# A change to a kernel

A Trainium2 kernel in raw Bass. Each change is traced through the code before it is run; then its result is given, and at the end why.

## The inputs

From the reference program:

~~~python
kernel_name = 'mk_gnn_ffn_d4_gnn_r32_06ce2b'
~~~

The reference program's inputs, by name, type and shape:

~~~text
x: float32 [3125, 256]
src: int32 [50000]
dst: int32 [50000]
edge_attr_50: float32 [50000, 50]
edge_type_8: int32 [50000]
edge_weight: float32 [50000]
node_vec: float32 [3125]
L0_gnn_weight: float32 [8, 8192]
L0_ffn_gate_w: float32 [256, 16]
L0_ffn_gate_b: float32 [16]
L0_ffn_w1: float32 [16, 256, 512]
L0_ffn_b1: float32 [16, 512]
L0_ffn_w2: float32 [16, 512, 256]
L0_ffn_b2: float32 [16, 256]
L0_ffn_gamma: float32 [256]
L0_ffn_beta: float32 [256]
L1_gnn_gat_w: float32 [256, 256]
L1_gnn_gat_a_src: float32 [4, 64]
L1_gnn_gat_a_tgt: float32 [4, 64]
L1_gnn_gat_b: float32 [256]
L1_gnn_ln_local_g: float32 [256]
L1_gnn_ln_local_b: float32 [256]
L1_gnn_ln_global_g: float32 [256]
L1_gnn_ln_global_b: float32 [256]
L1_gnn_ln2_g: float32 [256]
L1_gnn_ln2_b: float32 [256]
L1_gnn_in_proj_w: float32 [512, 256]
L1_gnn_conv_w: float32 [256, 4]
L1_gnn_conv_b: float32 [256]
L1_gnn_x_proj_w: float32 [48, 256]
L1_gnn_dt_proj_w: float32 [256, 16]
L1_gnn_dt_proj_b: float32 [256]
L1_gnn_A_log: float32 [256, 16]
L1_gnn_D_param: float32 [256]
L1_gnn_out_proj_w: float32 [256, 256]
L1_gnn_wl: float32 [256, 256]
L1_gnn_wg: float32 [256, 256]
L1_gnn_ff1_w: float32 [512, 256]
L1_gnn_ff1_b: float32 [512]
L1_gnn_ff2_w: float32 [256, 512]
L1_gnn_ff2_b: float32 [256]
L1_ffn_W_gat: float32 [256, 16]
L1_ffn_att_src: float32 [4, 4]
L1_ffn_att_dst: float32 [4, 4]
L1_ffn_b_gat: float32 [16]
L1_ffn_ln_gamma: float32 [16]
L1_ffn_ln_beta: float32 [16]
L1_ffn_W1: float32 [4, 256, 512]
L1_ffn_b1: float32 [4, 512]
L1_ffn_W2: float32 [4, 512, 256]
L1_ffn_b2: float32 [4, 256]
L1_ffn_edge_index: int32 [2, 32768]
L2_gnn_W: float32 [8, 256, 32]
L2_gnn_a: float32 [8, 64]
L2_ffn_gate_w: float32 [256, 8]
L2_ffn_gate_b: float32 [8]
L2_ffn_w1: float32 [8, 256, 1024]
L2_ffn_b1: float32 [8, 1024]
L2_ffn_w2: float32 [8, 1024, 256]
L2_ffn_b2: float32 [8, 256]
L3_gnn_mlp_w1: float32 [50, 256]
L3_gnn_mlp_b1: float32 [256]
L3_gnn_mlp_w2: float32 [256, 256]
L3_gnn_mlp_b2: float32 [256]
L3_gnn_lin1_w: float32 [256, 256]
L3_gnn_lin2_w: float32 [256, 256]
L3_gnn_lin2_b: float32 [256]
L3_gnn_lin_w: float32 [256, 256]
L3_gnn_lin_b: float32 [256]
L3_ffn_router_w1: float32 [256, 128]
L3_ffn_router_b1: float32 [128]
L3_ffn_router_w2: float32 [128, 6]
L3_ffn_router_b2: float32 [6]
L3_ffn_expert_w1: float32 [6, 256, 256]
L3_ffn_expert_b1: float32 [6, 256]
L3_ffn_expert_w2: float32 [6, 256, 256]
L3_ffn_expert_b2: float32 [6, 256]
L3_ffn_expert_w3: float32 [6, 256, 256]
L3_ffn_expert_b3: float32 [6, 256]
~~~

## The kernel

This version passes the check below. Parts that the changes do not touch are left out, as marked.

~~~python
import math
from contextlib import ExitStack
import numpy as np
import concourse.bass as bass
from concourse import mybir
ALU = mybir.AluOpType
ACT = mybir.ActivationFunctionType
AX_X = mybir.AxisListType.X
F32 = mybir.dt.float32
I32 = mybir.dt.int32
BF16 = mybir.dt.bfloat16
RMAX = bass.bass_isa.ReduceOp.max
ds = bass.ds
N, D, E = 3125, 256, 50000
P = 125
# ... lines 16 to 44 left out
    def sb(self, name, shape, dt=F32):
        self.k.uid += 1
        return self.ctx.enter_context(self.nc.sbuf_tensor(f"{name}_{self.k.uid}", shape, dt))
    def ps(self, name, shape, dt=F32):
        self.k.uid += 1
        return self.ctx.enter_context(self.nc.psum_tensor(f"{name}_{self.k.uid}", shape, dt))
# ... lines 51 to 68 left out
def split_index(nc, c, node, tile_of, lo, whole, size=P):
# ... lines 70 to 79 left out
        made, loaded = s.sem("made"), s.sem("loaded")
# ... lines 81 to 99 left out
KC = ECP // 4
def sort_edges(k, cols, edge, edge_w, small, fld, slot_i):
    nc = k.nc
    with stage(k) as s:
        dst_f, t_of, lo, whole = (s.sb(n, [128, ECP]) for n in ("dst_f", "t_of", "lo", "whole"))
# ... lines 105 to 107 left out
        tri, before, ones = s.sb("tri", [128, 128], BF16), s.sb("before", [KC, 4, EC], BF16), s.sb("ones_b", [128, 128], BF16)
        tot, wide = s.sb("tot", [KC, NT, 4], BF16), s.sb("wide", [KC, 3, 4, 128], BF16)
        cnt, part, nb, end, base, one = (s.sb(n, [128, NT]) for n in ("cnt", "part", "nb", "end", "base", "one"))
# ... lines 111 to 117 left out
        ps, ps_pos, ps_s = s.ps("ps", [P, 4, 512]), s.ps("ps_pos", [128, 2, 512]), s.ps("ps_s", [128, 512])
# ... lines 119 to 281 left out
        ps = s.ps("turned", [128, 4, 512])
# ... lines 283 to 315 left out
def make_records(k, fld, slot_i, attr_t, m_w1, m_b1, m_w2, m_b2, noise):
# ... lines 317 to 319 left out
    with stage(k) as s:
        attr = s.sb("attr", [K1, R, GE])
        hid, hs = s.sb("hid", [128, 2, 2, GE]), s.sb("hs", [128, 2, 2, GE])
# ... lines 323 to 325 left out
        w2, b2 = s.sb("w2", [128, 2, D]), s.sb("b2", [128, D])
        ps_h, ps_f = s.ps("ps_h", [128, 2, 2, 512]), s.ps("ps_f", [128, 2, G, D])
# ... lines 328 to 428 left out
        self.n_in, self.attr, self.w1, self.b1, self.w2, self.b2 = n_in, attr, w1, b1, w2, b2
# ... lines 430 to 439 left out
        ps = s.ps("ps", [P, G, 512])
# ... lines 441 to 458 left out
            both = s.sb("both", [128, G, H2])
# ... lines 460 to 671 left out
def attention_and_inputs(k, table, idx, acc, heads, vt, xn_d, cols, u, w_in, conv_w, conv_b, x_proj, dt_w, dt_b):
# ... lines 673 to 688 left out
    with stage(k) as s:
# ... lines 690 to 692 left out
        both = s.sb("both", [128, G, H2])
# ... lines 694 to 698 left out
        ps, ps_b, ps_v, weight = s.ps("ps", [P, 3, 512]), s.ps("ps_b", [128, G * 128]), s.ps("ps_v", [128, 512]), s.ps("weight", [128, G, heads])
# ... lines 700 to 704 left out
        loaded, made, in_mm, in_read, chain, convd, acted, exps, squared, used, summed = (
            s.sem(n) for n in ("loaded", "made", "in_mm", "in_read", "chain", "convd", "acted", "exps", "squared", "used", "summed"))
# ... lines 707 to 977 left out
def first_of_max(nc, dve, c, score, best, onehot, ramp, tmp, pick):
    L = score.shape[-1]
    wide = lambda a: a.unsqueeze(2).to_broadcast([P, NT, L])
# ... lines 981 to 985 left out
def gates(k, cols, gate, n_exp, w, bias, mode, router=None, scores=None, choice=None, also=()):
    nc = k.nc
    L = n_exp
    with stage(k) as s:
# ... lines 990 to 992 left out
        m1, m2, pick, w1, w2 = (s.sb(n, [P, NT]) for n in ("m1", "m2", "pick", "w1", "w2"))
        w_sb, b_sb = s.sb("w", [128, 2, L]), s.sb("b", [P, L])
        ps = s.ps("ps", [P, 512])
# ... lines 996 to 1001 left out
        with s.block() as block:
# ... lines 1003 to 1058 left out
            def _(dve):
                c = Chain(dve, chain)
                wide = lambda a: a.unsqueeze(2).to_broadcast([P, NT, L])
# ... lines 1062 to 1101 left out
def front(k, rows, cols, tokens_d, n_exp, w, bias, mode, choice, router=None, also=(), kept=()):
    nc = k.nc
    L = n_exp
    STEP = 5
    GROUPS = NT // STEP
    with stage(k) as s:
        sb3 = lambda n: s.sb(n, [P, NT, L])
        lg, tmp, oh1, oh2, rest, ramp = (sb3(n) for n in ("lg", "tmp", "oh1", "oh2", "rest", "ramp"))
        m1, m2, pick, w1, w2 = (s.sb(n, [P, NT]) for n in ("m1", "m2", "pick", "w1", "w2"))
# ... lines 1111 to 1113 left out
        ps_t, ps = s.ps("ps_t", [128, 4, 512]), s.ps("ps", [P, 512])
# ... lines 1115 to 1123 left out
        span = lambda g: slice(g * STEP, (g + 1) * STEP)
        with s.block() as block:
# ... lines 1126 to 1218 left out
            def _(dve):
                c = Chain(dve, chain)
                wide = lambda a: a.unsqueeze(2).to_broadcast([P, NT, L])
                def measure(g):
                    for t in range(g * STEP, (g + 1) * STEP):
                        c.step(nc.vector.bn_stats(stats[:, t, :], k.x[:, t, :]))
                    c.wait()
                    for t in range(g * STEP, (g + 1) * STEP):
                        c.step(nc.vector.bn_aggr(mv[:, t, :], stats[:, t, :]))
                    c.wait()
                    nc.vector.tensor_scalar(veps[:, span(g)], mv[:, span(g), 1], EPS, None, ALU.add).then_inc(var, 1)
# ... lines 1230 to 1274 left out
def route(k, choice, slot_i, block_i, token_i, to_i, n_exp, chosen, blocks, cut, capacity=None, loads=()):
    nc = k.nc
    L = n_exp
    LN, BR = cut.lanes, cut.rows
# ... lines 1279 to 1281 left out
    with stage(k) as s:
# ... lines 1283 to 1285 left out
        earlier = s.sb("earlier", [P, L, NT])
# ... lines 1287 to 1301 left out
        made, chain, summed, mm, marked, found, halved, places = (s.sem(n) for n in ("made", "chain", "summed", "mm", "marked", "found", "halved", "places"))
# ... lines 1303 to 1410 left out
def fetch_pairs(k, table, wt, rows, norm=None, out=None, sort=False):
    nc = k.nc
    STEP, R = 5, 4
    GROUPS = NT // STEP
    answers = table.rearrange("(q t p) f -> p q t f", q=2, p=P)
    with stage(k) as s:
# ... lines 1417 to 1419 left out
        span = lambda g: slice(g * STEP, (g + 1) * STEP)
        base = rows if norm else k.x
# ... lines 1422 to 1426 left out
            g_sb = s.sb("gamma", [P, D])
            g_in, var, sd, shifted, normed = (s.sem(n) for n in ("g_in", "var", "sd", "shifted", "normed"))
        with s.block() as block:
# ... lines 1430 to 1463 left out
            def _(dve):
                c = Chain(dve, chain)
                def weigh(g):
                    for q in range(2):
                        n = 2 * g + q
                        dve.wait_ge(got_in[n % R], 32 * (n // R + 1))
                        for t in range(g * STEP, (g + 1) * STEP):
                            if q:
                                dve.wait_ge(used, 2 * STEP * g + t % STEP + 1)
                            nc.vector.scalar_tensor_tensor(base[:, t, :], got[:, n % R, t % STEP, :], wt[:, q, t:t + 1], base[:, t, :], ALU.mult, ALU.add).then_inc(used, 1)
                    dve.wait_ge(used, 2 * STEP * (g + 1))
                def measure(g):
                    for t in range(g * STEP, (g + 1) * STEP):
                        c.step(nc.vector.bn_stats(stats[:, t, :], rows[:, t, :]))
                    c.wait()
                    for t in range(g * STEP, (g + 1) * STEP):
                        c.step(nc.vector.bn_aggr(mv[:, t, :], stats[:, t, :]))
                    c.wait()
                    nc.vector.tensor_scalar(veps[:, span(g)], mv[:, span(g), 1], EPS, None, ALU.add).then_inc(var, 1)
                def shifts(g):
                    dve.wait_ge(sd, g + 1)
                    c.link(nc.vector.reciprocal(rstd[:, span(g)], veps[:, span(g)]))
                    nc.vector.scalar_tensor_tensor(shift[:, span(g)], mv[:, span(g), 0], -1.0, rstd[:, span(g)], ALU.mult, ALU.mult).then_inc(shifted, 1)
# ... lines 1487 to 1501 left out
def fetch_rows(k, table, slot_i, wt, chosen, rows, norm=None, clean=None, out=None):
    nc = k.nc
    RING, STEP = 10, 5
    GROUPS = NT // STEP
    BIG = 3.4028234e38
    with stage(k) as s:
# ... lines 1508 to 1510 left out
        span = lambda g: slice(g * STEP, (g + 1) * STEP)
# ... lines 1512 to 1514 left out
            g_sb, b_sb = s.sb("gamma", [P, D]), s.sb("beta", [P, D])
# ... lines 1516 to 1518 left out
        with s.block() as block:
# ... lines 1520 to 1527 left out
            def _(sp):
                if norm:
                    sp.dma_start(b_sb[:], norm[1].partition_broadcast(P)).then_inc(g_in, 16)
                    sp.dma_start(g_sb[:], norm[0].partition_broadcast(P)).then_inc(g_in, 16)
# ... lines 1532 to 1547 left out
            def _(dve):
# ... lines 1549 to 1563 left out
                def measure(g):
                    for t in range(g * STEP, (g + 1) * STEP):
                        c.step(nc.vector.bn_stats(stats[:, t, :], rows[:, t, :]))
                    c.wait()
                    for t in range(g * STEP, (g + 1) * STEP):
                        c.step(nc.vector.bn_aggr(mv[:, t, :], stats[:, t, :]))
                    c.wait()
                    nc.vector.tensor_scalar(veps[:, span(g)], mv[:, span(g), 1], EPS, None, ALU.add).then_inc(var, 1)
                def shifts(g):
                    dve.wait_ge(sd, g + 1)
                    c.link(nc.vector.reciprocal(rstd[:, span(g)], veps[:, span(g)]))
                    nc.vector.scalar_tensor_tensor(shift[:, span(g)], mv[:, span(g), 0], -1.0, rstd[:, span(g)], ALU.mult, ALU.mult).then_inc(shifted, 1)
                def add(g):
                    wide = lambda a: a[:].unsqueeze(1).to_broadcast([P, STEP, D])
# ... lines 1578 to 1624 left out
def block_experts(k, table, token_i, result, block_i, x, blocks, cut, sort=False, shift=None, to_i=None, held=None, ahead=None):
    nc = k.nc
    FC = x.f // 128
    FM = 2 if x.wm is not None else 0
    TB, LN, BR = cut.tiles, cut.lanes, cut.rows
# ... lines 1630 to 1645 left out
    with stage(k) as s:
# ... lines 1647 to 1650 left out
        hid = s.sb("hid", [128, 2, FC, BR])
# ... lines 1652 to 1654 left out
        ps_t, ps_h, ps_o = s.ps("ps_t", [128, 2, 512]), s.ps("ps_h", [128, 4, 512]), s.ps("ps_o", [LN, 2, 512])
# ... lines 1656 to 1659 left out
        b2_in, t_mm, t_ev, h_mm, h_sb, o_mm, o_done, made = (s.sem(n) for n in ("b2_in", "t_mm", "t_ev", "h_mm", "h_sb", "o_mm", "o_done", "made"))
# ... lines 1661 to 1670 left out
        with s.block() as block:
            @block.sync
            def _(sp):
                sp.dma_start(b2[:], x.b2.partition_broadcast(LN)).then_inc(b2_in, 16)
# ... lines 1675 to 1691 left out
            def _(pe):
# ... lines 1693 to 1712 left out
                def middle(n):
                    pe.wait_ge(h_sb, fill["up", n, FC - 1] + 1)
# ... lines 1715 to 1720 left out
                def down(n):
# ... lines 1722 to 1727 left out
                    last, count = (mid, FM) if FM else (hid, FC)
                    for t in range(TB):
# ... lines 1730 to 1732 left out
                        for c in range(count):
                            ins = nc.tensor.matmul(ps_o[:, m % 2, 0:D], last[:, n % 2, c, t * LN:(t + 1) * LN], weights(c), start=c == 0, stop=c == count - 1)
                        ins.then_inc(o_mm, 1)
# ... lines 1736 to 1749 left out
            def _(act):
                def up(n):
                    act.wait_ge(w_in[load_of(n) % R], 16 * (load_of(n) // R + 1))
                    for f in range(FC):
                        at = fill["up", n, f]
                        act.wait_ge(h_mm, at + 1)
                        nc.scalar.activation(hid[:, n % 2, f, :], ps_h[:, at % 4, 0:BR], x.func, bias=part(n, x.at_b1 + f, 1)).then_inc(h_sb, 1)
                def middle(n):
                    for f in range(FM):
                        at = fill["mid", n, f]
                        act.wait_ge(h_mm, at + 1)
                        nc.scalar.activation(mid[:, n % 2, f, :], ps_h[:, at % 4, 0:BR], x.func, bias=part(n, x.at_bm + f, 1)).then_inc(h_sb, 1)
                up(0)
                if sort:
                    act.dma_start(keys[:], k.keys_d.partition_broadcast(P)).then_inc(keys_in, 16)
                if shift is not None:
                    act.dma_start(shift_sb[:], shift.partition_broadcast(P)).then_inc(shift_in, 16)
# ... lines 1767 to 1772 left out
            def _(dve):
                if cleared:
                    nc.vector.memset(zero[:], 0.0).then_inc(made, 1)
                def columns(n):
                    dve.wait_ge(t_mm, n + 1)
                    nc.vector.tensor_copy(xT[:, n % 2, :, :], ps_t[:, n % 2, 0:2 * BR].rearrange("p (c n) -> p c n", c=2)).then_inc(t_ev, 1)
                def answers(n):
# ... lines 1780 to 1785 left out
                    for t in range(TB):
                        m = TB * n + t
                        dve.wait_ge(o_mm, m + 1)
                        nc.vector.tensor_tensor(y[:, n % 2, t, :], ps_o[:, m % 2, 0:D], b2[:, e * D:(e + 1) * D] if ahead else b2[:, ds(e * D, D)], ALU.add).then_inc(o_done, 1)
                def place(t, half, c):
                    me, edge = k.key[:, t:t + 1], t * P
                    lo, hi = (0, HALF) if half == 0 else (HALF, N)
                    if edge > lo:
                        at = slice(lo, min(edge, hi))
                        c.link(nc.vector.tensor_scalar(junk[:, at], keys[:, at], me, None, ALU.is_le, ALU.add, accum_out=parts[:, 2 * half, t:t + 1]))
                    if edge < hi:
                        at = slice(max(edge, lo), hi)
# ... lines 1798 to 1808 left out
                for n in range(blocks):
# ... lines 1810 to 1820 left out
                    if shift is not None and n >= blocks - 7 and n < blocks - 2:
                        at = slice(5 * (n - blocks + 7), 5 * (n - blocks + 8))
# ... lines 1823 to 1825 left out
            def _(pool):
                if sort:
                    nc.gpsimd.memset(before[:], 1.0).then_inc(ready, 1)
                    pool.wait_ge(ready, 1)
                    nc.gpsimd.affine_select(out=before[:], in_=before[:], compare_op=ALU.is_gt, fill=0.0, base=0,
# ... lines 1831 to 1865 left out
class Experts:
    def __init__(self, n, f, func, w1, b1, w2, b2, wm=None, bm=None):
        self.n, self.f, self.func, self.w1, self.b1, self.w2, self.b2, self.wm, self.bm = n, f, func, w1, b1, w2, b2, wm, bm
def finish_norm(k, v, add=None, gamma=None, beta=None, to_x=True, width=D, also=()):
    nc = k.nc
    with stage(k) as s:
# ... lines 1872 to 1874 left out
        g_sb, b_sb = s.sb("gamma", [P, width]), s.sb("beta", [P, width])
        g_in, chain, var, sd, shifted, normed, scaled, moved = (s.sem(n) for n in ("g_in", "chain", "var", "sd", "shifted", "normed", "scaled", "moved"))
        into = k.x if to_x else v
        with s.block() as block:
            @block.sync
            def _(sp):
                sp.dma_start(g_sb[:], gamma.partition_broadcast(P)).then_inc(g_in, 16)
                sp.dma_start(b_sb[:], beta.partition_broadcast(P)).then_inc(g_in, 16)
# ... lines 1883 to 1895 left out
            def _(dve):
# ... lines 1897 to 1913 left out
                for t in range(0, NT, STEP):
                    wide = lambda a: a[:].unsqueeze(1).to_broadcast([P, STEP, width])
                    dve.wait_ge(normed, t + STEP)
                    nc.vector.tensor_tensor(v[:, t:t + STEP, :], v[:, t:t + STEP, :], wide(g_sb), ALU.mult).then_inc(scaled, 1)
                    dve.wait_ge(scaled, t // STEP + 1)
                    c.step(nc.vector.tensor_tensor(into[:, t:t + STEP, :], v[:, t:t + STEP, :], into[:, t:t + STEP, :] if to_x else wide(b_sb), ALU.add))
# ... lines 1920 to 1928 left out
def head(k, rows, cols, proj, w, width, table, heads=0, a_src=None, a_tgt=None, vt=None, src_out=None, tgt=None, top_all=None,
# ... lines 1930 to 1934 left out
    STEP = 5
    GROUPS = NT // STEP
    kept = width + heads if tgt is not None else width
    with stage(k) as s:
# ... lines 1939 to 1941 left out
        ps_t, ps = s.ps("ps_t", [128, 4, 512]), s.ps("ps", [P, 4, 512])
        w_in, chain, var, sd, rows_done, turned, copied, mm, evac, stored, kept_rows, shifted = (
            s.sem(n) for n in ("w_in", "chain", "var", "sd", "rows_done", "turned", "copied", "mm", "evac", "stored", "kept_rows", "shifted"))
        wa_done, topped, spread, lowered, raised, out, listed = (s.sem(n) for n in ("wa_done", "topped", "spread", "lowered", "raised", "out", "listed"))
# ... lines 1946 to 1954 left out
        span = lambda g: slice(g * STEP, (g + 1) * STEP)
        src_cols, tgt_cols = proj[:, :, width:width + heads], proj[:, :, width + heads:W]
        table_rows = table.rearrange("(t p) f -> p t f", p=P)
        with s.block() as block:
            @block.sync
            def _(sp):
                sp.dma_start(w_sb[:, :, 0:width], w.rearrange("(c p) f -> p c f", p=128)).then_inc(w_in, 16)
                if heads:
                    sp.dma_start(a_sb[:, 0, :], a_src.partition_broadcast(128)).then_inc(w_in, 16)
                    sp.dma_start(a_sb[:, 1, :], a_tgt.partition_broadcast(128)).then_inc(w_in, 16)
                if bias is not None:
                    sp.dma_start(b_sb[:], bias.partition_broadcast(P)).then_inc(w_in, 16)
# ... lines 1967 to 1977 left out
                if vt is not None:
                    sp.wait_ge(raised, 2)
# ... lines 1980 to 1994 left out
            def _(pe):
                def turn(t):
# ... lines 1997 to 1999 left out
                    nc.tensor.transpose(ps_t[:, t % 4, 0:P], rows[:, t, 0:128], k.ident[0:P, 0:P])
                    nc.tensor.transpose(ps_t[:, t % 4, P:2 * P], rows[:, t, 128:256], k.ident[0:P, 0:P]).then_inc(turned, 1)
# ... lines 2002 to 2017 left out
            def _(act):
# ... lines 2019 to 2021 left out
                def copy(t):
                    act.wait_ge(turned, t + 1)
                    nc.scalar.activation(cols[:, :, t * P:(t + 1) * P], ps_t[:, t % 4, 0:2 * P].rearrange("p (c n) -> p c n", c=2), ACT.Copy).then_inc(copied, 1)
# ... lines 2025 to 2035 left out
                if vt is not None:
                    act.wait_ge(lowered, 1)
                    nc.scalar.activation(u[:, :, 0:heads], low_src[:], ACT.Exp).then_inc(raised, 1)
                    nc.scalar.activation(u[:, :, heads:H2], low_src[:], ACT.Exp, scale=0.2).then_inc(raised, 1)
# ... lines 2040 to 2042 left out
            def _(dve):
                c = Chain(dve, chain)
                def measure(g):
                    for t in range(g * STEP, (g + 1) * STEP):
                        c.step(nc.vector.bn_stats(stats[:, t, :], k.x[:, t, :]))
                    c.wait()
                    for t in range(g * STEP, (g + 1) * STEP):
                        c.step(nc.vector.bn_aggr(mv[:, t, :], stats[:, t, :]))
                    c.wait()
                    nc.vector.tensor_scalar(veps[:, span(g)], mv[:, span(g), 1], EPS, None, ALU.add).then_inc(var, 1)
# ... lines 2053 to 2057 left out
                measure(0)
                measure(1)
# ... lines 2060 to 2065 left out
                for g in range(1, GROUPS):
                    if g + 1 < GROUPS:
                        measure(g + 1)
# ... lines 2069 to 2080 left out
                if vt is not None:
                    dve.wait_ge(spread, 1)
                    wide = top_all[:].unsqueeze(1).to_broadcast([P, NT, heads])
                    nc.vector.tensor_tensor(low_src[:], src_cols, wide, ALU.subtract).then_inc(lowered, 1)
                    c.link(nc.vector.tensor_tensor(low_tgt[:], tgt_cols, wide, ALU.add))
                    c.link(nc.vector.tensor_scalar(vt[:, :, 0:heads], low_tgt[:], 0.8, 0.0, ALU.mult, ALU.min))
                    nc.vector.tensor_scalar(vt[:, :, heads:H2], low_tgt[:], -0.8, 0.0, ALU.mult, ALU.min).then_inc(lowered, 1)
def divide(k, agg, out, heads, eps, add=None, bias=None, width=D):
    nc = k.nc
    HD = width // heads
    with stage(k) as s:
# ... lines 2092 to 2095 left out
        with s.block() as block:
            @block.sync
            def _(sp):
                if bias is not None:
                    sp.dma_start(b_sb[:], bias.partition_broadcast(P)).then_inc(b_in, 16)
# ... lines 2101 to 2129 left out
def local_branch(k, agg, rows, xn_rows, local_d, heads, gamma, beta, bias):
    nc = k.nc
    HD = D // heads
    STEP = 5
    GROUPS = NT // STEP
    with stage(k) as s:
        den, inv = s.sb("den", [P, NT, heads]), s.sb("inv", [P, NT, heads])
        consts = s.sb("consts", [P, 3, D])
# ... lines 2138 to 2140 left out
        loaded, chain, raised, summed, lows, highs, used, var, sd, shifted, normed, done, stored = (
            s.sem(n) for n in ("loaded", "chain", "raised", "summed", "lows", "highs", "used", "var", "sd", "shifted", "normed", "done", "stored"))
        rows_in = [s.sem(f"rows_in{g}") for g in range(GROUPS)]
        span = lambda g: slice(g * STEP, (g + 1) * STEP)
        wide = lambda q: consts[:, q, :].unsqueeze(1).to_broadcast([P, STEP, D])
        with s.block() as block:
            @block.sync
            def _(sp):
                for q, v in enumerate((gamma, beta, bias)):
                    sp.dma_start(consts[:, q, :], v.partition_broadcast(P)).then_inc(loaded, 16)
# ... lines 2151 to 2159 left out
            def _(pool):
                pool.wait_ge(loaded, 48)
                for g in range(GROUPS):
                    pool.wait_ge(rows_in[g], 32)
                    nc.gpsimd.tensor_tensor(rows[:, span(g), :], rows[:, span(g), :], wide(2), ALU.add).then_inc(raised, 1)
            @block.scalar
            def _(act):
                def parts(g):
                    act.wait_ge(summed, g + 1)
# ... lines 2169 to 2182 left out
            def _(dve):
                c = Chain(dve, chain)
                def add(g):
# ... lines 2186 to 2189 left out
                    dve.wait_ge(raised, g + 1)
                    nc.vector.tensor_tensor(rows[:, span(g), :], agg[:, span(g), 0:D], rows[:, span(g), :], ALU.add).then_inc(summed, 1)
                def measure(g):
                    dve.wait_ge(lows, g + 1)
                    c.link(nc.vector.tensor_scalar(low[:, g % 2, :, :], low[:, g % 2, :, :], 1.0, -1.0, ALU.min, ALU.add))
                    dve.wait_ge(highs, g + 1)
                    nc.vector.tensor_tensor(rows[:, span(g), :], low[:, g % 2, :, :], high[:, g % 2, :, :], ALU.add).then_inc(used, 1)
                    dve.wait_ge(used, g + 1)
                    for t in range(g * STEP, (g + 1) * STEP):
                        c.step(nc.vector.bn_stats(stats[:, t, :], rows[:, t, :]))
                    c.wait()
                    for t in range(g * STEP, (g + 1) * STEP):
                        c.step(nc.vector.bn_aggr(mv[:, t, :], stats[:, t, :]))
                def scale(g):
                    dve.wait_ge(normed, (g + 1) * STEP)
                    c.link(nc.vector.tensor_tensor(rows[:, span(g), :], rows[:, span(g), :], wide(0), ALU.mult))
                    nc.vector.tensor_tensor(rows[:, span(g), :], rows[:, span(g), :], wide(1), ALU.add).then_inc(done, 1)
# ... lines 2207 to 2209 left out
                for g in range(GROUPS):
                    if g + 1 < GROUPS:
                        add(g + 1)
                    measure(g)
                c.wait()
                nc.vector.tensor_scalar(veps[:], mv[:, :, 1], EPS, None, ALU.add).then_inc(var, 1)
                dve.wait_ge(sd, 1)
                c.link(nc.vector.reciprocal(rstd[:], veps[:]))
                nc.vector.scalar_tensor_tensor(shift[:], mv[:, :, 0], -1.0, rstd[:], ALU.mult, ALU.mult).then_inc(shifted, 1)
                dve.wait_ge(loaded, 48)
                for g in range(GROUPS):
                    scale(g)
def global_tail(k, local_d, y_d, xn_d, gamma, beta, wl, wg, w1_d, b1_d, w2_d, b2_d, gamma2, beta2):
    nc = k.nc
    STEP, F = 5, 512
    GROUPS, FC = NT // STEP, 4
    PARTS = ((0, 3 * P), (3 * P, 2 * P))
    TURNS, TURNS_H = STEP, (STEP + 1) // 2
    RELUS = FC * len(PARTS)
    WEIGHTS = 5
    span = lambda g: slice(g * STEP, (g + 1) * STEP)
    at_turn = lambda g: g * (TURNS + TURNS_H) - (TURNS_H if g else 0)
    at_turn_h = lambda g: at_turn(g + 1) + (TURNS if g + 1 < GROUPS else 0)
    with stage(k) as s:
        xn, y, local = (s.sb(n, [P, NT, D]) for n in ("xn", "y", "local"))
# ... lines 2235 to 2244 stand in the diff
            s.sem(n) for n in ("attn_done", "turned", "copied", "m_mm", "gated", "gate_used", "h_done", "h_mm", "relued", "o_mm", "v_done"))
        y_in, xn_in, local_in = ([s.sem(f"{n}{g}") for g in range(GROUPS)] for n in ("y_in", "xn_in", "local_in"))
        wide = lambda q: consts[:, q, :].unsqueeze(1).to_broadcast([P, STEP, D])
# ... lines 2248 to 2261 stand in the diff
                        sp.dma_start(w_mix[:, 0:2, :], wl.rearrange("(c p) f -> p c f", p=128)).then_inc(w_in, 16)
                        sp.dma_start(w_mix[:, 2:4, :], wg.rearrange("(c p) f -> p c f", p=128)).then_inc(w_in, 16)
                        sp.dma_start(w1[:], w1_d[0].rearrange("(c p) f -> p c f", p=128)).then_inc(w_in, 16)
                        sp.dma_start(b1[:], b1_d).then_inc(w_in, 16)
# ... lines 2266 to 2280 stand in the diff
            @block.tensor
            def _(pe):
                def room(n):
                    if n >= 2:
                        pe.wait_ge(copied, n - 1)
                def turn(g):
                    pe.wait_ge(local_in[g], 32)
                    pe.wait_ge(attn_done, g + 1)
                    for j in range(STEP):
                        n, t = at_turn(g) + j, g * STEP + j
                        room(n)
                        for q, rows in enumerate((local, y)):
                            for c in range(2):
                                ins = nc.tensor.transpose(ps_t[:, n % 2, (2 * q + c) * P:(2 * q + c + 1) * P], rows[:, t, c * 128:(c + 1) * 128], k.ident[0:P, 0:P])
                        ins.then_inc(turned, 1)
                def turn_h(g):
                    for q in range(TURNS_H):
                        n = at_turn_h(g) + q
                        room(n)
                        for j in range(2 * q, min(2 * q + 2, STEP)):
                            t = g * STEP + j
                            pe.wait_ge(h_done, t + 1)
                            for c in range(2):
                                ins = nc.tensor.transpose(ps_t[:, n % 2, (2 * c + j % 2) * P:(2 * c + j % 2 + 1) * P], local[:, t, c * 128:(c + 1) * 128], k.ident[0:P, 0:P])
                        ins.then_inc(turned, 1)
                def mix(g):
# ... lines 2307 to 2316 stand in the diff
                    for f in range(FC):
                        for q, (lo, m) in enumerate(PARTS):
                            n = g * RELUS + f * len(PARTS) + q
                            if n >= 2:
                                pe.wait_ge(relued, n - 1)
                            for c in range(2):
                                ins = nc.tensor.matmul(ps_h[:, n % 2, 0:m], w1[:, c, f * 128:(f + 1) * 128], h_cols[:, c, lo:lo + m], start=c == 0, stop=c == 1)
                            ins.then_inc(h_mm, 1)
                def down(g):
# ... lines 2326 to 2335 stand in the diff
                        turn(g)
                    if g:
                        turn_h(g - 1)
                    if g < GROUPS:
                        if g == 0:
                            pe.wait_ge(w_in, 16 * WEIGHTS)
                        mix(g)
                    if g:
# ... lines 2344 to 2346 left out
            def _(act):
                def normal(v, g):
                    act.wait_ge(var[v], g + 1)
                    nc.scalar.activation(veps[:, v, span(g)], veps[:, v, span(g)], ACT.Sqrt).then_inc(sd[v], 1)
                    act.wait_ge(shifted[v], g + 1)
                    for t in range(g * STEP, (g + 1) * STEP):
                        nc.scalar.activation(y[:, t, :], y[:, t, :], ACT.Identity, bias=shift[:, v, t:t + 1], scale=rstd[:, v, t:t + 1]).then_inc(normed[v], 1)
                def copy(g):
                    for j in range(STEP):
                        n = at_turn(g) + j
                        act.wait_ge(turned, n + 1)
                        nc.scalar.activation(pair_cols[:, :, j * P:(j + 1) * P], ps_t[:, n % 2, 0:4 * P].rearrange("p (c n) -> p c n", c=4), ACT.Copy).then_inc(copied, 1)
                def copy_h(g):
                    for q in range(TURNS_H):
                        n, two = at_turn_h(g) + q, min(2, STEP - 2 * q)
                        act.wait_ge(turned, n + 1)
                        nc.scalar.activation(h_cols[:, :, 2 * q * P:(2 * q + two) * P], ps_t[:, n % 2, 0:4 * P].rearrange("p (c n) -> p c n", c=2)[:, :, 0:two * P], ACT.Copy).then_inc(copied, 1)
# ... lines 2364 to 2372 stand in the diff
                            n = g * RELUS + f * len(PARTS) + q
# ... lines 2374 to 2396 stand in the diff
                    for t in range(g * STEP, (g + 1) * STEP):
# ... lines 2398 to 2409 stand in the diff
                def mixed(g):
                    dve.wait_ge(turned, at_turn(g) + TURNS)
                    dve.wait_ge(attn_done, g + 1)
# ... lines 2413 to 2442 stand in the diff
LOG1P = (((2.32168651, 0.432406789), (1.42473573, 2.70210317), (0.0822518061, 3.25746822), (-1.00935771, 1.10606219)), 0.00523269429)
def selective_scan(k, xc, z, dt, u, a_log, d_param, w_out, table):
    nc = k.nc
    SN, CH, R = STATES, 447, 4
    CUTS = [(lo, min(lo + CH, N)) for lo in range(0, N, CH)]
    STEPS = len(CUTS) * SN
    PROJECT_AT, KEEP_AT, MOVE_AT = (4, 9), (6, 11), (11, 15)
    done_by = [0] + [hi // P for _, hi in CUTS]
    pair_of = lambda c, e: [t for t in range(done_by[c], done_by[c + 1]) if (t - done_by[c]) // 2 == e]
    moved_before = lambda n: sum(len(pair_of(q // 2, q % 2)) for q in range(n) if q % 2 == n % 2)
    with stage(k) as s:
# ... lines 2454 to 2459 left out
        gated, p_mm, p_read, moved = s.sem("gated"), s.sem("p_mm"), s.sem("p_read"), [s.sem(f"moved{e}") for e in range(2)]
        loaded, raised, negated, exps, carried, ins_done, c_done, scanned, prods, y_mm, y_read = (
            s.sem(n) for n in ("loaded", "raised", "negated", "exps", "carried", "ins", "c_done", "scanned", "prods", "y_mm", "y_read"))
# ... lines 2463 to 2466 left out
        both = lambda row, m: row.unsqueeze(1).to_broadcast([128, 2, m])
        with s.block() as block:
            @block.sync
            def _(sp):
# ... lines 2471 to 2474 left out
                for n in range(STEPS):
# ... lines 2476 to 2479 left out
                    sp.dma_start(rows[:, n % R, :, 0:hi - lo], k.bc_d[:, n % SN, lo:hi].partition_broadcast(128)).then_inc(row_in[n % R], 16)
# ... lines 2481 to 2484 left out
            def _(pool):
                def move(c, e):
                    pool.wait_ge(p_read, 2 * c + e + 1)
                    for i, t in enumerate(pair_of(c, e)):
# ... lines 2489 to 2502 left out
            def _(pe):
                def products(c, e):
                    pe.wait_ge(gated, c + 1)
                    if c or e:
                        pe.wait_ge(p_read, 2 * c + e)
                    for i, t in enumerate(pair_of(c, e)):
# ... lines 2509 to 2525 left out
            def _(act):
# ... lines 2527 to 2531 left out
                def outputs(n):
                    act.wait_ge(row_in[n % R], 16 * (n // R + 1))
                    nc.scalar.activation(row_c[:, 0:size(n)], rows[:, n % R, 1, 0:size(n)], ACT.Copy).then_inc(c_done, 1)
                act.wait_ge(loaded, 48)
                nc.scalar.activation(A[:], al[:], ACT.Exp).then_inc(raised, 1)
# ... lines 2537 to 2544 left out
                outputs(0)
                decays(1)
                for n in range(STEPS):
# ... lines 2548 to 2551 left out
                    if n + 1 < STEPS:
                        act.wait_ge(prods, n + 1)
                        outputs(n + 1)
# ... lines 2555 to 2559 left out
            def _(dve):
                dve.wait_ge(raised, 1)
# ... lines 2562 to 2579 left out
                def finish(c):
                    lo, hi = CUTS[c]
                    dve.wait_ge(y_mm, SN * (c + 1))
                    dve.wait_ge(pair_in[c], 32)
                    for h in range(2):
                        ins = nc.vector.scalar_tensor_tensor(xc[:, h, lo:hi], xc[:, h, lo:hi], dp[:, h:h + 1], ps_y[:, h, 0:hi - lo], ALU.mult, ALU.add)
                    ins.then_inc(y_read, 1)
                    dve.wait_ge(y_read, c + 1)
                    nc.vector.tensor_tensor(z[:, :, lo:hi], xc[:, :, lo:hi], z[:, :, lo:hi], ALU.mult).then_inc(gated, 1)
                scan(0)
                for n in range(STEPS):
                    if n + 1 < STEPS:
                        scan(n + 1)
                    if n % SN == 0 and n:
                        finish(n // SN - 1)
                    product(n)
                finish(len(CUTS) - 1)
def small_edge_sums(k, table, tgt, top, agg, src_c, dst_c):
# ... lines 2598 to 2603 left out
    with stage(k) as s:
        idx, dsti = s.sb("idx", [Q, GT], I32), s.sb("dsti", [Q, GT], I32)
        dstf, tile_of, lo, minus_lo = (s.sb(n, [Q, GT]) for n in ("dstf", "tile_of", "lo", "minus_lo"))
# ... lines 2607 to 2617 left out
        ps_s, ps_q, weighed, ps = s.ps("ps_s", [Q, 2, 2, 512]), s.ps("ps_q", [Q, 512]), s.ps("weighed", [Q, 2, 512]), s.ps("ps", [P, 512])
        loaded, made, chain, known, topped = (s.sem(n) for n in ("loaded", "made", "chain", "known", "topped"))
# ... lines 2620 to 2624 left out
        with s.block() as block:
            @block.sync
            def _(sp):
# ... lines 2628 to 2630 left out
                for g in range(LG):
                    if g >= 2:
                        sp.wait_ge(far_done, g - 1)
                    sp.dma_start(lo_rows[:, g % 2, :], k.ffn_lo_r[g * J * Q:(g + 1) * J * Q].partition_broadcast(P)).then_inc(row_in[g % 2], 16)
            @block.gpsimd
            def _(pool):
                nc.gpsimd.iota(r125[:], [[1, P]], base=0, channel_multiplier=0, allow_small_or_imprecise_dtypes=True).then_inc(made, 1)
                nc.gpsimd.iota(r25[:], [[1, NT]], base=0, channel_multiplier=0, allow_small_or_imprecise_dtypes=True).then_inc(made, 1)
                nc.gpsimd.iota(minus_p[:], [[0, 1]], base=0, channel_multiplier=-1, allow_small_or_imprecise_dtypes=True).then_inc(made, 1)
# ... lines 2640 to 2801 left out
def two_linears(k, agg, wa, ba, wb, bb):
    nc = k.nc
    GROUPS = [(t, min(t + 4, NT)) for t in range(0, NT, 4)]
    NG = len(GROUPS)
    with stage(k) as s:
# ... lines 2807 to 2810 left out
        ps_t, ps_a, ps_b = s.ps("ps_t", [128, 2, 512]), s.ps("ps_a", [128, 2, 2, 512]), s.ps("ps_b", [P, 2, 512])
        loaded, biased, turned, copied, a_mm, a_read, exped, logged, hidden, b_mm, added = (
            s.sem(n) for n in ("loaded", "biased", "turned", "copied", "a_mm", "a_read", "exped", "logged", "hidden", "b_mm", "added"))
        width = lambda g: (GROUPS[g][1] - GROUPS[g][0]) * P
        with s.block() as block:
            @block.sync
            def _(sp):
                sp.dma_start(b_b[:], bb.partition_broadcast(P)).then_inc(loaded, 16)
# ... lines 2819 to 2827 left out
            def _(pe):
                def turn(g):
                    for t in range(*GROUPS[g]):
                        if t >= 2:
                            pe.wait_ge(copied, t - 1)
                        nc.tensor.transpose(ps_t[:, t % 2, 0:P], agg[:, t, 0:128], k.ident[0:P, 0:P])
                        nc.tensor.transpose(ps_t[:, t % 2, P:2 * P], agg[:, t, 128:256], k.ident[0:P, 0:P]).then_inc(turned, 1)
# ... lines 2835 to 2879 left out
            def _(dve):
                def copies(g):
                    for t in range(*GROUPS[g]):
# ... lines 2883 to 2886 left out
                        nc.vector.tensor_copy(cols[:, g % 2, :, j * P:(j + 1) * P], ps_t[:, t % 2, 0:2 * P].rearrange("p (c n) -> p c n", c=2)).then_inc(copied, 1)
# ... lines 2888 to 2988 left out
            global_tail(k, tiles("local"), tiles("sorted"), tiles("xn"), a["L1_gnn_ln_global_g"], a["L1_gnn_ln_global_b"], a["wl"], a["wg"],
                            a["ff1_w"], a["ff1_b"], a["ff2_w"], a["L1_gnn_ff2_b"], a["L1_gnn_ln2_g"], a["L1_gnn_ln2_b"])
# ... lines 2991 to 3036 left out
def layouts(v):
    def col(e, fill=0):
        return np.concatenate([e, np.full(ECP * 128 - E, fill, e.dtype)]).reshape(ECP, 128).T
    hid = lambda b: np.ascontiguousarray(b.reshape(b.shape[0], -1, 128).transpose(0, 2, 1).reshape(b.shape[0] * 128, -1))
# ... lines 3041 to 3077 left out
~~~

## The check

Each version is built for the chip and then run in the instruction-level simulator with its race detector on. The run must end, and the outputs must be finite and agree with the reference within bounds. A version can fail by a data race, a semaphore race, a deadlock, NaN or inf, wrong values, a read of memory that it has not written, or a refusal by the build. The simulator fills memory that was never written with NaN and refuses most reads of bytes that still belong to an earlier tile. The race detector takes semaphore waits and drains, with what follows from them, as order. Queue order serves between TensorE's matmuls and transposes, except in the row-tile case below; on another engine it does not order a compute instruction's write after an earlier compute instruction's read, whatever the distance. It also counts as data races, when nothing orders them, two engines on one PSUM bank and 32-partition quadrant, reads included; two matmuls from different row tiles of one tiling mode into one bank and quadrant; and two Pool instructions in which different Q7 cores both read or both write the same 16 partitions, the cores being counted from each operand's start partition. A wait on an engine's compute instruction covers its earlier compute instructions. Most reads of SBUF or PSUM bytes last written under another tensor's name are refused, padding included.

## Change 1, to the kernel above

~~~diff
--- before.py
+++ after.py
@@ -2235,10 +2235,10 @@
         consts = s.sb("consts", [P, 5, D])
         w_mix, w1, w2, b1 = s.sb("w_mix", [128, 4, D]), s.sb("w1", [128, 2, F]), s.sb("w2", [128, FC, D]), s.sb("b1", [128, FC])
         pair_cols, h_cols = s.sb("pair_cols", [128, 4, STEP * P]), s.sb("h_cols", [128, 2, STEP * P])
-        hid, gate, base = s.sb("hid", [128, FC, STEP * P]), s.sb("gate", [P, 2, D]), s.sb("base", [P, 2, STEP, D])
+        hid, gate, base = s.sb("hid", [128, FC, STEP * P]), s.sb("gate", [P, STEP, D]), s.sb("base", [P, 2, STEP, D])
         stats, mv = s.sb("stats", [P, 2, NT, 6]), s.sb("mv", [P, 2, NT, 2])
         veps, rstd, shift = (s.sb(n, [P, 2, NT]) for n in ("veps", "rstd", "shift"))
-        ps_t, ps_m, ps_h, ps_o = s.ps("ps_t", [128, 2, 512]), s.ps("ps_m", [P, 2, 512]), s.ps("ps_h", [128, 2, 512]), s.ps("ps_o", [P, 2, 512])
+        ps_t, ps_m, ps_h, ps_o = s.ps("ps_t", [128, 2, 512]), s.ps("ps_m", [P, 4, D]), s.ps("ps_h", [128, 2, 512]), s.ps("ps_o", [P, 4, D])
         loaded, w_in, chain, summed, raised, based = (s.sem(n) for n in ("loaded", "w_in", "chain", "summed", "raised", "based"))
         var, sd, shifted, normed = ([s.sem(f"{n}{v}") for v in range(2)] for n in ("var", "sd", "shifted", "normed"))
         attn_done, turned, copied, m_mm, gated, gate_used, h_done, h_mm, relued, o_mm, v_done = (
@@ -2248,14 +2248,13 @@
         with s.block() as block:
             @block.sync
             def _(sp):
+                for q in (3, 0, 1, 2, 4):
+                    sp.dma_start(consts[:, q, :], (gamma, beta, gamma2, beta2, b2_d)[q].partition_broadcast(P)).then_inc(loaded, 16)
                 for g in range(GROUPS):
                     for lo, hi in SPLIT:
                         sp.dma_start(y[lo:hi, span(g), :], y_d[lo:hi, span(g), :]).then_inc(y_in[g], 16)
                     for lo, hi in SPLIT:
                         sp.dma_start(xn[lo:hi, span(g), :], xn_d[lo:hi, span(g), :]).then_inc(xn_in[g], 16)
-                    if g == 0:
-                        for q, v in enumerate((gamma, beta, gamma2, beta2, b2_d)):
-                            sp.dma_start(consts[:, q, :], v.partition_broadcast(P)).then_inc(loaded, 16)
                     for lo, hi in SPLIT:
                         sp.dma_start(local[lo:hi, span(g), :], local_d[lo:hi, span(g), :]).then_inc(local_in[g], 16)
                     if g == 0:
@@ -2266,15 +2265,17 @@
                         sp.dma_start(w2[:], w2_d[0].rearrange("(c p) f -> p c f", p=128)).then_inc(w_in, 16)
             @block.gpsimd
             def _(pool):
+                pool.wait_ge(loaded, 80)
                 for g in range(GROUPS):
+                    if g < 3:
+                        nc.gpsimd.tensor_tensor(k.x[:, span(g), :], k.x[:, span(g), :], wide(3), ALU.add).then_inc(raised, 1)
                     pool.wait_ge(y_in[g], 32)
                     pool.wait_ge(xn_in[g], 32)
                     nc.gpsimd.tensor_tensor(y[:, span(g), :], y[:, span(g), :], xn[:, span(g), :], ALU.add).then_inc(summed, 1)
-                pool.wait_ge(loaded, 80)
-                for g in range(GROUPS):
-                    nc.gpsimd.tensor_tensor(k.x[:, span(g), :], k.x[:, span(g), :], wide(3), ALU.add).then_inc(raised, 1)
                 for g in range(GROUPS):
                     pool.wait_ge(h_done, STEP * (g + 1))
+                    if g in (1, 2):
+                        nc.gpsimd.tensor_tensor(k.x[:, span(g + 2), :], k.x[:, span(g + 2), :], wide(3), ALU.add).then_inc(raised, 1)
                     if g >= 2:
                         pool.wait_ge(v_done, STEP * (g - 1))
                     nc.gpsimd.tensor_tensor(base[:, g % 2, :, :], local[:, span(g), :], wide(4), ALU.add).then_inc(based, 1)
@@ -2307,10 +2308,10 @@
                     for j in range(STEP):
                         t = g * STEP + j
                         pe.wait_ge(copied, at_turn(g) + j + 1)
-                        if t >= 2:
-                            pe.wait_ge(gated, t - 1)
+                        if t >= 4:
+                            pe.wait_ge(gated, t - 3)
                         for c in range(4):
-                            ins = nc.tensor.matmul(ps_m[:, t % 2, 0:D], pair_cols[:, c, j * P:(j + 1) * P], w_mix[:, c, :], start=c == 0, stop=c == 3)
+                            ins = nc.tensor.matmul(ps_m[:, t % 4, :], pair_cols[:, c, j * P:(j + 1) * P], w_mix[:, c, :], start=c == 0, stop=c == 3)
                         ins.then_inc(m_mm, 1)
                 def up(g):
                     pe.wait_ge(copied, at_turn_h(g) + TURNS_H)
@@ -2326,10 +2327,10 @@
                     pe.wait_ge(relued, (g + 1) * RELUS)
                     for j in range(STEP):
                         t = g * STEP + j
-                        if t >= 2:
-                            pe.wait_ge(v_done, t - 1)
+                        if t >= 4:
+                            pe.wait_ge(v_done, t - 3)
                         for c in range(FC):
-                            ins = nc.tensor.matmul(ps_o[:, t % 2, 0:D], hid[:, c, j * P:(j + 1) * P], w2[:, c, :], start=c == 0, stop=c == FC - 1)
+                            ins = nc.tensor.matmul(ps_o[:, t % 4, :], hid[:, c, j * P:(j + 1) * P], w2[:, c, :], start=c == 0, stop=c == FC - 1)
                         ins.then_inc(o_mm, 1)
                 for g in range(GROUPS + 1):
                     if g < GROUPS:
@@ -2364,9 +2365,9 @@
                 def gates(g):
                     for t in range(g * STEP, (g + 1) * STEP):
                         act.wait_ge(m_mm, t + 1)
-                        if t >= 2:
-                            act.wait_ge(gate_used, t - 1)
-                        nc.scalar.activation(gate[:, t % 2, :], ps_m[:, t % 2, 0:D], ACT.Sigmoid).then_inc(gated, 1)
+                        if t >= STEP:
+                            act.wait_ge(gate_used, t - STEP + 1)
+                        nc.scalar.activation(gate[:, t % STEP, :], ps_m[:, t % 4, :], ACT.Sigmoid).then_inc(gated, 1)
                 def relus(g):
                     for f in range(FC):
                         for q, (lo, m) in enumerate(PARTS):
@@ -2374,23 +2375,27 @@
                             act.wait_ge(h_mm, n + 1)
                             nc.scalar.activation(hid[:, f, lo:lo + m], ps_h[:, n % 2, 0:m], ACT.Relu, bias=b1[:, f:f + 1]).then_inc(relued, 1)
                 normal(0, 0)
+                normal(0, 1)
                 act.wait_ge(w_in, 16 * WEIGHTS)
-                for g in range(GROUPS + 1):
+                for g in range(GROUPS + 2):
                     if g < GROUPS:
                         copy(g)
-                    if g:
+                    if 1 <= g <= GROUPS:
                         copy_h(g - 1)
-                    if g + 1 < GROUPS:
-                        normal(0, g + 1)
                     if g < GROUPS:
                         gates(g)
-                    if g:
+                    if g >= 2:
+                        normal(1, g - 2)
+                    if 1 <= g <= GROUPS:
                         relus(g - 1)
-                        normal(1, g - 1)
+                    if g + 2 < GROUPS:
+                        normal(0, g + 2)
             @block.vector
             def _(dve):
                 c = Chain(dve, chain)
                 def measure(v, g):
+                    if v == 0:
+                        dve.wait_ge(summed, g + 1)
                     for t in range(g * STEP, (g + 1) * STEP):
                         c.step(nc.vector.bn_stats(stats[:, v, t, :], y[:, t, :]))
                     c.wait()
@@ -2398,12 +2403,11 @@
                         c.step(nc.vector.bn_aggr(mv[:, v, t, :], stats[:, v, t, :]))
                     c.wait()
                     nc.vector.tensor_scalar(veps[:, v, span(g)], mv[:, v, span(g), 1], EPS, None, ALU.add).then_inc(var[v], 1)
+                def shifts(v, g):
                     dve.wait_ge(sd[v], g + 1)
                     c.link(nc.vector.reciprocal(rstd[:, v, span(g)], veps[:, v, span(g)]))
                     nc.vector.scalar_tensor_tensor(shift[:, v, span(g)], mv[:, v, span(g), 0], -1.0, rstd[:, v, span(g)], ALU.mult, ALU.mult).then_inc(shifted[v], 1)
                 def attention(g):
-                    dve.wait_ge(summed, g + 1)
-                    measure(0, g)
                     dve.wait_ge(normed[0], (g + 1) * STEP)
                     c.link(nc.vector.tensor_tensor(y[:, span(g), :], y[:, span(g), :], wide(0), ALU.mult))
                     nc.vector.tensor_tensor(y[:, span(g), :], y[:, span(g), :], wide(1), ALU.add).then_inc(attn_done, 1)
@@ -2413,30 +2417,42 @@
                     c.link(nc.vector.tensor_tensor(local[:, span(g), :], local[:, span(g), :], y[:, span(g), :], ALU.subtract))
                     for t in range(g * STEP, (g + 1) * STEP):
                         dve.wait_ge(gated, t + 1)
-                        nc.vector.tensor_tensor(local[:, t, :], local[:, t, :], gate[:, t % 2, :], ALU.mult).then_inc(gate_used, 1)
+                        nc.vector.tensor_tensor(local[:, t, :], local[:, t, :], gate[:, t % STEP, :], ALU.mult).then_inc(gate_used, 1)
                         dve.wait_ge(gate_used, t + 1)
                         nc.vector.tensor_tensor(local[:, t, :], local[:, t, :], y[:, t, :], ALU.add).then_inc(h_done, 1)
-                def finish(g):
+                def outputs(g):
                     dve.wait_ge(based, g + 1)
                     for t in range(g * STEP, (g + 1) * STEP):
                         dve.wait_ge(o_mm, t + 1)
-                        nc.vector.tensor_tensor(y[:, t, :], ps_o[:, t % 2, 0:D], base[:, g % 2, t % STEP, :], ALU.add).then_inc(v_done, 1)
+                        nc.vector.tensor_tensor(y[:, t, :], ps_o[:, t % 4, :], base[:, g % 2, t % STEP, :], ALU.add).then_inc(v_done, 1)
                     dve.wait_ge(v_done, (g + 1) * STEP)
                     measure(1, g)
+                def finish(g):
                     dve.wait_ge(normed[1], (g + 1) * STEP)
                     c.link(nc.vector.tensor_tensor(y[:, span(g), :], y[:, span(g), :], wide(2), ALU.mult))
                     dve.wait_ge(raised, g + 1)
                     c.step(nc.vector.tensor_tensor(k.x[:, span(g), :], k.x[:, span(g), :], y[:, span(g), :], ALU.add))
                 dve.wait_ge(loaded, 80)
+                measure(0, 0)
+                shifts(0, 0)
+                measure(0, 1)
                 attention(0)
-                for g in range(GROUPS + 1):
-                    if g + 1 < GROUPS:
-                        attention(g + 1)
+                shifts(0, 1)
+                attention(1)
+                for g in range(GROUPS + 2):
+                    if g >= 2:
+                        outputs(g - 2)
+                    if g + 2 < GROUPS:
+                        measure(0, g + 2)
                     if g < GROUPS:
                         dve.wait_ge(local_in[g], 32)
                         mixed(g)
-                    if g:
-                        finish(g - 1)
+                    if g >= 2:
+                        shifts(1, g - 2)
+                        finish(g - 2)
+                    if g + 2 < GROUPS:
+                        shifts(0, g + 2)
+                        attention(g + 2)
 STATES, DT_RANK = 16, 16
 BC = 2 * STATES
 DT_ROW = BC
~~~

### Trace

1. Hunks in order.
 - `gate` becomes `[P, STEP, D]`. `ps_m` and `ps_o` go from `[P, 2, 512]` to `[P, 4, D]`.
 - The five `consts` loads on `loaded` move to the front of the sync queue.
 - Pool: `wait_ge(loaded, 80)` comes first. The `k.x` additions (`raised`) are split into g = 0..2 in the first loop and spans 3 and 4 in the second.
 - PE `mix`: slot `t % 4`, wait `gated >= t - 3`. PE `down`: slot `t % 4`, wait `v_done >= t - 3`.
 - ACT `gates`: slot `t % STEP` of `gate`, slot `t % 4` of `ps_m`, wait `gate_used >= t - STEP + 1`. The ACT loop is reordered over GROUPS + 2 trips.
 - DVE: `measure` is split into `measure` and `shifts`, `finish` into `outputs` and `finish`, and the loop runs GROUPS + 2 trips.

2. Layout of `ps_m`. D = 256 fp32 is 1024 bytes per slot. The old slot was 512 fp32, 2048 bytes, exactly one bank, so t and t + 1 were in different banks. The new tensor is 4 × 1024 = 4096 bytes, two banks: slots 0 and 1 share one, slots 2 and 3 the other. No 1024-byte slot crosses a bank. Size is unchanged, so PSUM capacity is not an issue. `ps_o` has the same layout.

3. Question: can the matmul of tile t + 1 run while ACT reads tile t in the same bank? Reader: `activation(gate[:, t % STEP, :], ps_m[:, t % 4, :], ACT.Sigmoid)`, after `act.wait_ge(m_mm, t + 1)`. Writer: `matmul(ps_m[:, t % 4, :], ...)`, after `copied >= at_turn(g) + j + 1` and, for t >= 4, `gated >= t - 3`.
 - t = 0: PE writes slot 0 and `m_mm` becomes 1. ACT in `gates(0)` may now read slot 0, bank 0.
 - t = 1: PE waits only for `copied >= 2`. That increment comes from `copy(0)`, before `gates(0)` on ACT, so it does not put the matmul after the sigmoid. The sigmoid's wait is `m_mm >= 1`, which does not include matmul 1 either. The pair (PE writes slot 1, ACT reads slot 0), bank 0, partitions 0..124, has no order in either direction.
 - Middle, t = 5: PE waits `gated >= 2`, covering reads 0 and 1. ACT's read of slot 0 for t = 4 needs `m_mm >= 5` only. Slots 0 and 1 share bank 0, so again nothing orders them.
 - Last, t = 23: slot 3, PE waits `gated >= 20`; the read of t = 22 (slot 2, same bank) signals `gated` 23. Unordered.

4. Could the `copied` chain save a case? ACT issues all five copies of a group before its gates, so every `copied` value `mix(g)` waits for precedes `gates(g)`. It never closes the pair. The Trainium skill's PSUM page ("PSUM bank collisions raise a hardware error") says two engines on one bank and quadrant collide even at disjoint columns, so guarding must be by bank. The check counts the same thing as a data race.

5. `ps_o`: the DVE reads `ps_o[:, t % 4, :]` after `o_mm >= t + 1`. PE's `down` for t = 1 has no `v_done` wait (t < 4), and `relued >= 10` comes from ACT before any `ps_o` read. Matmul 1 in bank 0 and the DVE's read of slot 0 are unordered: the same fault, met later.

6. Accumulation bits: the first matmul of slot 1 clears the bits of the whole bank. Slot 0's group was already complete in PE order, and clearing leaves data alone. Values are not damaged by the flags.

7. Deadlock, head of the loops: DVE runs `measure(0,0)`, `shifts(0,0)`, `measure(0,1)`, `attention(0)`, `shifts(0,1)`, `attention(1)`. ACT runs `normal(0,0)`, then `normal(0,1)`; each `var` and `shifted` precedes what is waited on. Trip 0: DVE `mixed(0)` needs `gated` up to 5, from ACT `gates(0)`; then `shifts(0,2)` needs `sd[0] >= 3`, from `normal(0,2)` after the gates, whose `var[0]` was signalled by `measure(0,2)`. It proceeds.

8. Deadlock, middle: the printed `down` for group 0, t = 4, waits `v_done >= 1`, which comes from `outputs(0)` on DVE trip 2. Before that DVE needs `attention(3)`, hence ACT `normal(0,3)` after `relus(0)`, whose `h_mm` come from `up(0)` ahead of `down(0)`. The call order of `up` and `down` in PE's loop is in lines left out; with `up` first, as `relued >= (g + 1) * RELUS` in `down` needs, it runs. Trip 2: `outputs(0)`, `measure(1,0)`, `mixed(2)` needs `gated` 15; ACT gives that before `normal(1,0)`, which then gets `shifted[1]` from `shifts(1,0)`. No cycle.

9. Deadlock, tail: `down(3)` t = 19 waits `v_done >= 16`, from `outputs(3)` on DVE trip 5. The work before it needs PE only through `mix(4)` and `up(3)`, both earlier. Trip 6 `outputs(4)` needs `o_mm` up to 25; t = 24 waits `v_done >= 21`, met by its own first tile. Closed.

10. Pool: `raised` reaches 3 for spans 0..2, then 4 and 5 for spans 3 and 4 at g = 1, 2 of the second loop, after `h_done >= 10` and `>= 15`. `finish(g)` waits `raised >= g + 1`, in span order. `base` reuse at g = 2 waits `v_done >= 5`. Closed.

11. SBUF rewrites: `gate` slot 0 at t = 5 waits `gate_used >= 1`, the read of t = 0. `pair_cols` in `copy(g + 1)` follows `gates(g)`, which waited for all `m_mm` of g. `y[:, t, :]` is rewritten by `outputs(g - 2)` after `mixed` saw the transposes and after its own reads. `gate` grows by 3 KiB; the stage's printed SBUF tensors are near 134 KiB, and the rest cannot be formed from the printed lines.

12. Ranking: the `ps_m` bank sharing (step 3) is met first, in group 0, and lacks an ordering edge on every schedule; `ps_o` (step 5) follows. No deadlock or refusal appears ahead of them. The forecast is a data race as a PSUM bank conflict between PE's matmul and ACT's sigmoid.

Verdict before the run: it fails with a data race (chance of passing: 4 in 100).

### Result

The version failed with a data race.

~~~text
PsumBankConflict: PSUM bank conflict (core 0): Activation READ(ps_m_458) and the earlier PE WRITE(ps_m_458) both use PSUM bank 2, partitions 0-31, and nothing orders them: the earlier instruction is PE instruction #4718 and engine Activation is only synchronized with PE instructions through #4714.
Prior Instruction I-44006 :  PE Matmult out=[dt.float32@ps_m_458_set+256:[[1024, 125], [1, 256]]] in=[dt.float32@w_mix_443_set+768:[[1024, 128], [1, 256]], dt.float32@pair_cols_447_set+2000:[[2500, 128], [1, 125]]] start_tensor_calc=False stop_tensor_calc=True tile_size=(128, 128) tile_position=(0, 0)  update:S[m_mm_478]++1
Current Instruction I-44620 : ACT Activation wait:S[m_mm_478]>=1 out=[dt.float32@gate_450_set:[[1280, 125], [1, 256]]] in=[dt.float32@ps_m_458_set:[[1024, 125], [1, 256]], 0, 1, 0] func=ActivationFunctionType.Sigmoid  update:S[gated_479]++1
~~~

## Trying a fix

Step 3: `ps_m_458_set` at slot 0 and `+256` at slot 1 share PSUM bank 2. Activation's `m_mm_478 >= 1` reaches only PE #4714; tile 1's last matmul is #4718. Step 5 gives the same slip in `ps_o`. Both need bank-wide slots; eight banks permit two each.

~~~diff
--- before.py
+++ after.py
@@ -2239,5 +2239,5 @@
         stats, mv = s.sb("stats", [P, 2, NT, 6]), s.sb("mv", [P, 2, NT, 2])
         veps, rstd, shift = (s.sb(n, [P, 2, NT]) for n in ("veps", "rstd", "shift"))
-        ps_t, ps_m, ps_h, ps_o = s.ps("ps_t", [128, 2, 512]), s.ps("ps_m", [P, 4, D]), s.ps("ps_h", [128, 2, 512]), s.ps("ps_o", [P, 4, D])
+        ps_t, ps_m, ps_h, ps_o = s.ps("ps_t", [128, 2, 512]), s.ps("ps_m", [P, 2, 512]), s.ps("ps_h", [128, 2, 512]), s.ps("ps_o", [P, 2, 512])
         loaded, w_in, chain, summed, raised, based = (s.sem(n) for n in ("loaded", "w_in", "chain", "summed", "raised", "based"))
         var, sd, shifted, normed = ([s.sem(f"{n}{v}") for v in range(2)] for n in ("var", "sd", "shifted", "normed"))
@@ -2309,8 +2309,8 @@
                         t = g * STEP + j
                         pe.wait_ge(copied, at_turn(g) + j + 1)
-                        if t >= 4:
-                            pe.wait_ge(gated, t - 3)
+                        if t >= 2:
+                            pe.wait_ge(gated, t - 1)
                         for c in range(4):
-                            ins = nc.tensor.matmul(ps_m[:, t % 4, :], pair_cols[:, c, j * P:(j + 1) * P], w_mix[:, c, :], start=c == 0, stop=c == 3)
+                            ins = nc.tensor.matmul(ps_m[:, t % 2, 0:D], pair_cols[:, c, j * P:(j + 1) * P], w_mix[:, c, :], start=c == 0, stop=c == 3)
                         ins.then_inc(m_mm, 1)
                 def up(g):
@@ -2328,8 +2328,8 @@
                     for j in range(STEP):
                         t = g * STEP + j
-                        if t >= 4:
-                            pe.wait_ge(v_done, t - 3)
+                        if t >= 2:
+                            pe.wait_ge(v_done, t - 1)
                         for c in range(FC):
-                            ins = nc.tensor.matmul(ps_o[:, t % 4, :], hid[:, c, j * P:(j + 1) * P], w2[:, c, :], start=c == 0, stop=c == FC - 1)
+                            ins = nc.tensor.matmul(ps_o[:, t % 2, 0:D], hid[:, c, j * P:(j + 1) * P], w2[:, c, :], start=c == 0, stop=c == FC - 1)
                         ins.then_inc(o_mm, 1)
                 for g in range(GROUPS + 1):
@@ -2368,5 +2368,5 @@
                         if t >= STEP:
                             act.wait_ge(gate_used, t - STEP + 1)
-                        nc.scalar.activation(gate[:, t % STEP, :], ps_m[:, t % 4, :], ACT.Sigmoid).then_inc(gated, 1)
+                        nc.scalar.activation(gate[:, t % STEP, :], ps_m[:, t % 2, 0:D], ACT.Sigmoid).then_inc(gated, 1)
                 def relus(g):
                     for f in range(FC):
@@ -2425,5 +2425,5 @@
                     for t in range(g * STEP, (g + 1) * STEP):
                         dve.wait_ge(o_mm, t + 1)
-                        nc.vector.tensor_tensor(y[:, t, :], ps_o[:, t % 4, :], base[:, g % 2, t % STEP, :], ALU.add).then_inc(v_done, 1)
+                        nc.vector.tensor_tensor(y[:, t, :], ps_o[:, t % 2, 0:D], base[:, g % 2, t % STEP, :], ALU.add).then_inc(v_done, 1)
                     dve.wait_ge(v_done, (g + 1) * STEP)
                     measure(1, g)
~~~

Neighbouring tiles now use different banks, and `t - 1` covers the read of tile t - 2. PSUM stays at eight banks. The tighter wait stops `down(0)` at t = 2 instead of t = 4; `outputs(0)` still needs only `mix(1)` and likely `up(0)` ahead of it. The five-slot `gate` and reordered loops remain. Their later waits, never reached in the failed run, are the remaining risk, but the recount finds no cycle. Chance of passing: 89 in 100.

The patched version passed the check.

The run confirms that bank-wide slots in `ps_m` and `ps_o`, with the matching waits, cure the race; neither half was run alone, and the patched version was not run on a chip. It gives up the four-slot PSUM depth and keeps the five-slot `gate` and the reordered loops. One correction: "Both need bank-wide slots" is too strong, since waits kept per bank could also serve. The need for `up(0)` is certain rather than likely, since `down(0)` waits for `relued` 8 and `relus(0)` waits for the `h_mm` of `up(0)`. Only its place before `down(0)` rests on left-out lines.

## Why change 1 failed

The deciding rule is the check's bank-and-quadrant rule, which the PSUM page of the Trainium skill shares even for disjoint columns. Before the change, `t % 2` with 512-wide slots put consecutive tiles in different banks, and the wait `t - 1` ordered the reuse of each.

A chip would be harmed where the accesses overlap: the same page reports `PSUM_COLLISION` and mostly wrong data for the colliding reader (this kernel on a chip: not run).

The trace in hindsight. The trace's forecast was right, by the true cause. Step 3 decided it at t = 1, with step 2's arithmetic. False or incomplete details:
- Step 3, "Last, t = 23": the last tile is t = 24, slot 0, with wait `gated` >= 21, while tile 21's read in the same bank signals 22.
- Step 3, "Middle, t = 5", and step 4, "It never closes the pair": t = 5 is the first tile of group 1, so PE waits for a `copied` value from `copy(1)`. ACT issues `copy(1)` after `gates(0)`, so that wait covers the read of t = 4. A race such as the one at t = 1 lies between tiles of one group.
- Step 5, "`relued >= 10`": RELUS is 4·2 = 8, so group 0 waits for 8.
- Step 9, "needs PE only through `mix(4)` and `up(3)`": this is incomplete rather than wrong in its conclusion, since `outputs(2)` also needs `o_mm` 15 from `down(2)`, which is likewise earlier than `down(3)` on PE.

Step 8 rested on the left-out `up`/`down` calls. The patched version ran to the end with these loops, under tighter waits. The `ps_o` fault of step 5 was not reported by a run; the patched version has removed it.

To carry over. When PSUM slots are narrowed below 2 KiB to hold more of them, recompute which slots share a bank. Then check that any two accesses by different engines to one bank and 32-partition quadrant are ordered, one way or the other, even where their columns are disjoint.
